# A change to a kernel

A Trainium2 kernel in raw Bass. Each change is traced through the code before it is run; then its result is given, and at the end why.

## The inputs

From the reference program:

~~~python
kernel_name = 'mk_flamingo_gated_d1_seqx_r4_98ec34'
~~~

The reference program's inputs, by name, type and shape:

~~~text
x: float32 [4, 512, 512]
ctx_512: float32 [4, 512, 128]
g_xattn: float32 [1]
g_ffn: float32 [1]
L0_xattn_Wq: float32 [128, 128]
L0_xattn_Wk: float32 [128, 128]
L0_xattn_gamma_raw: float32 []
L0_ffn_router_w: float32 [512, 8]
L0_ffn_gate_up_w: float32 [8, 512, 512]
L0_ffn_down_w: float32 [8, 256, 512]
L0_ffn_shared_gate_w: float32 [512, 256]
L0_ffn_shared_up_w: float32 [512, 256]
L0_ffn_shared_down_w: float32 [256, 512]
~~~

## The kernel

This version passes the check below. Parts that the changes do not touch are left out, as marked.

~~~python
from contextlib import ExitStack
import concourse.bass as bass
from concourse import mybir
F32 = mybir.dt.float32
F16 = mybir.dt.float16
BF16 = mybir.dt.bfloat16
I32 = mybir.dt.int32
U32 = mybir.dt.uint32
U8 = mybir.dt.uint8
I8 = mybir.dt.int8
ALU = mybir.AluOpType
ACT = mybir.ActivationFunctionType
AX_X = mybir.AxisListType.X
P = 128
EPS = 1e-5
TOP_K_RATIO = 0.3
HEADS = 4
BIG = 1e30
COUNTS = 5
Z_START = 0.52
def flamingo_gated_block(nc, x, ctx_in, g_xattn, g_ffn, wq, wk, gamma_raw, router_w, gate_up_w, down_w,
                         sh_gate_w, sh_up_w, sh_down_w, out):
    B, N, D = x.shape
    C = ctx_in.shape[2]
    E, _, F2 = gate_up_w.shape
    I = F2 // 2
    T = B * N
    RT = N // P
    GRP = P // RT
    DC = D // P
    IC = I // P
    CAP = T // P
    COLS = E * CAP
    MT = 2 * T // P + E - 1
    ROW = D + E
    SCALE = 1.0 / (float(C // HEADS) ** 0.5 * HEADS)
    KTH = max(1, int(N * TOP_K_RATIO))
    WIN = 8
    AIM = KTH - WIN / 2 - 0.5
    SHARE = RT // 2
    DENS = N * 0.348
    SAMPLE = N // 2
    STRIDES = (1.1, 0.7, 0.6, 0.3)
    XG = 4
    assert C == P and N == D == 512 and COLS == P and F2 == 512 and RT == 4 and B == 4
    EARLY = -(-(2 * 2 * N - E * (P - 1)) // P)
    PLAN = ((0, EARLY), (EARLY, MT))
    assert EARLY == 9 and MT == 39
    JOBS = ([("S", n) for n in range(2 * RT)] + [("M", t) for t in range(4)]
            + [("S", n) for n in range(2 * RT, 3 * RT)] + [("M", t) for t in range(4, 7)]
            + [("S", n) for n in range(3 * RT, 4 * RT)] + [("M", t) for t in range(7, MT)])
    NJ = len(JOBS)
    def is_m(j):
        return JOBS[j][0] == "M"
    def m_count(j):
        return sum(1 for kind, _ in JOBS[:j] if kind == "M")
    def x_slot(j):
        kind, n = JOBS[j]
        return n % RT if kind == "S" else 2 + n % 2
    def job_of(kind, n):
        return JOBS.index((kind, n))
    def s_count_like(j):
        return sum(1 for k in range(j) if JOBS[k][0] == "S" and k % 2 == j % 2)
    def shared_before(j):
        last = [n for kind, n in JOBS[:j] if kind == "S"]
        return last[-1] if last and j - job_of("S", last[-1]) <= RT else None
    def slot_uses_before(j):
        last = [k for k in range(j) if x_slot(k) == x_slot(j)]
        return last[-1] + 1 if last else 0
    x2_rows = nc.dram_tensor("x2_rows", (T + P, ROW), F32).ap()
    with ExitStack() as stack:
        def sb(name, shape, dt=F32):
            return stack.enter_context(nc.sbuf_tensor(name, shape, dt))
        def sem(name):
            return stack.enter_context(nc.semaphore(name))
        w_gu = sb("w_gu", [P, E * DC * F2])
        w_dn = sb("w_dn", [P, E * IC * D])
        w_shgu = sb("w_shgu", [P, DC, F2])
        w_shdn = sb("w_shdn", [P, IC, D])
        w_rt = sb("w_rt", [P, DC, GRP])
        sim = sb("sim", [P, B, RT, N])
        tmp = sb("tmp", [P, RT, N])
# ... lines 83 to 85 left out
        x2 = sb("x2", [P, RT, D])
        xT = sb("xT", [P, RT, DC, P])
        xg = sb("xg", [P, XG, ROW])
        y_sb = sb("y_sb", [P, 2, D])
# ... lines 90 to 120 left out
        bad = sb("bad", [P, RT + 1], BF16)
        bad_i = sb("bad_i", [1, RT + 1], I32)
        logit = sb("logit", [P, RT, E])
        v8 = sb("v8", [P, RT, 8])
        i8 = sb("i8", [P, RT, 8], U32)
        prob = sb("prob", [P, RT, 2])
        ef = sb("ef", [P, 2, 2, RT])
        oh = sb("oh", [P, 2, 2, RT, E])
        ohp = sb("ohp", [P, 2, RT, E])
        payl = sb("payl", [P, 2, RT, E])
        mask = sb("mask", [P, 2, RT, E], BF16)
        mpre = sb("mpre", [P, 2, RT + 1, E], BF16)
        rsel = sb("rsel", [P, 2, RT, E])
        rank = sb("rank", [P, 2 * RT])
        slot_i = sb("slot_i", [P, 3, 2 * RT], I32)
        tok = sb("tok", [P, B * RT])
        msumx = sb("msumx", [P, COLS], BF16)
        tab_f = sb("tab_f", [P, P])
        unused = sb("unused", [P, MT - EARLY])
        col_v = sb("col_v", [P, 4])
        el_b = sb("el_b", [P, 1], BF16)
        place = sb("place", [P, MT - EARLY])
        part_i = sb("part_i", [P, 3], I32)
        cols = sb("cols", [P, 8])
        part, r_of, e_of, thr_col, spare = cols[:, 0:1], cols[:, 1:2], cols[:, 2:3], cols[:, 3:5], cols[:, 5:6]
        idx = sb("idx", [P, MT], I32)
        etab = sb("etab", [1, MT], I32)
        oh_e = sb("oh_e", [P, MT, E])
        p_t = sb("p_t", [P, XG])
        p_junk = sb("p_junk", [P, XG, E])
        ident = sb("ident", [P, P])
        upper = sb("upper", [P, P], BF16)
        ones = sb("ones", [P, P], BF16)
        iota = sb("iota", [P, P])
        iota8 = iota[:, 0:E]
        f_b = [stack.enter_context(nc.psum_tensor(f"front{n}", [P, 512], F32)) for n in range(2)]
        x_b = stack.enter_context(nc.psum_tensor("turned_x", [P, 512], F32))
        h_b = stack.enter_context(nc.psum_tensor("turned_h", [P, 512], F32))
        y_b = [stack.enter_context(nc.psum_tensor(f"down{n}", [P, 512], F32)) for n in range(2)]
        g_b = [stack.enter_context(nc.psum_tensor(f"gate_up{n}", [P, 512], F32)) for n in range(2)]
        late = w_gu[:, 5 * DC * F2:8 * DC * F2]
        ctxT = [late[:, 0:512], late[:, 1024:1536], late[:, 4096:4608], late[:, 5120:5632]]
        qT = [late[:, 512:1024], late[:, 1536:2048], late[:, 4608:5120], late[:, 5632:6144]]
        ctx_sb = late[:, 2048:4096].rearrange("p (b i c) -> p b i c", b=B, i=RT)
        ones_f = xg[:, 1, 0:P]
        wqk = y_sb[:, 0, 0:2 * C].rearrange("p (a c) -> p a c", a=2)
        mqk = y_sb[:, 1, 0:C]
        logitT = tmp[:, 0, 0:P]
        in_slot = tmp[:, 2, :].bitcast(F16).rearrange("p (n r) -> p n r", r=P)
        in_col = tmp[:, 3, :].bitcast(F16).rearrange("p (n c) -> p n c", c=COLS)
        zeros = xg[:, 0, :]
        ge = ge_words[:, :].bitcast(U8).rearrange("p (i n) -> p i n", i=RT)
        def sim_bank(n):
            if n < 2 * RT:
                return (f_b[0], f_b[1], y_b[0], y_b[1], g_b[0], g_b[1], f_b[0], f_b[1])[n]
            if n < 3 * RT:
                return (y_b[0], y_b[1], g_b[0], g_b[1])[n % RT]
            return x_b
        def rank_bank(b):
            return (x_b if b == 0 else f_b[0])[:, 0:RT * E]
        ctx_loaded = [sem(f"ctx_loaded_{n}") for n in range(B)]
        x_in = [sem(f"x_in_{n}") for n in range(B)]
        wqk_in = sem("wqk_in")
        scal_in = sem("scal_in")
        shw_in = sem("shw_in")
        rtw_in = sem("rtw_in")
        exw_in = sem("exw_in")
        pool_step = sem("pool_step")
        one_ready = sem("one_ready")
        vector_step = sem("vector_step")
        scalar_step = sem("scalar_step")
        const_ready = sem("const_ready")
        zero_ready = sem("zero_ready")
        wide_ready = sem("wide_ready")
        scal_ready = sem("scal_ready")
        gates_bc = sem("gates_bc")
        gates_ready = sem("gates_ready")
        m_ps = sem("m_ps")
        m_ready = sem("m_ready")
        ctxT_ps = sem("ctxT_ps")
        ctxT_ready = sem("ctxT_ready")
        qT_ps = sem("qT_ps")
        qT_ready = sem("qT_ready")
        sim_ps = sem("sim_ps")
        sim_ready = sem("sim_ready")
        ln_in = sem("ln_in")
        ln_out = sem("ln_out")
        pow_in = sem("pow_in")
        pow_out = sem("pow_out")
        affine_in = sem("affine_in")
        affine_out = sem("affine_out")
        probe_ready = sem("probe_ready")
        sign_ready = sem("sign_ready")
        counted = sem("counted")
        below_ready = sem("below_ready")
        top8_ready = sem("top8_ready")
        bad_in = sem("bad_in")
        bad_ps = sem("bad_ps")
        bad_read = sem("bad_read")
        tanh_ready = sem("tanh_ready")
        value_ready = sem("value_ready")
        masked = sem("masked")
        at_ps = sem("at_ps")
        at_used = sem("at_used")
        own_added = sem("own_added")
        pow2_in = sem("pow2_in")
        pow2_out = sem("pow2_out")
        x2_in = sem("x2_in")
        x2_ready = sem("x2_ready")
        x2t_ps = sem("x2t_ps")
        x2t_done = sem("x2t_done")
        logitT_ps = sem("logitT_ps")
        logitT_done = sem("logitT_done")
        logit_ps = sem("logit_ps")
        logit_used = sem("logit_used")
        top2 = sem("top2")
        prob_ready = sem("prob_ready")
        prob_used = sem("prob_used")
        mask_ready = sem("mask_ready")
        rank_ps = sem("rank_ps")
        rank_used = sem("rank_used")
        slot_oh = sem("slot_oh")
        payload = sem("payload")
        msum_ready = sem("msum_ready")
        n_ps = sem("n_ps")
        elig_ready = sem("elig_ready")
        pos_ps = sem("pos_ps")
        place_ready = sem("place_ready")
        table_ps = sem("table_ps")
        table_used = sem("table_used")
        idx_ps = sem("idx_ps")
        plan_ready = sem("plan_ready")
        gu_ps = sem("gu_ps")
        silu_ready = sem("silu_ready")
        h_ready = sem("h_ready")
        ht_ps = sem("ht_ps")
        ht_done = sem("ht_done")
        y_ps = sem("y_ps")
        y_done = sem("y_done")
        gathered = [sem(f"gathered_{n}") for n in range(XG)]
        xt_ps = sem("xt_ps")
        xt_done = sem("xt_done")
        p_ready = sem("p_ready")
        scattered = sem("scattered")
        rows_out = [sem(f"rows_out_{b}") for b in range(B)]
# ... lines 266 to 275 left out
        def _(sp):
            def load_ctx(b):
                sp.dma_start(ctx_sb[:, b], ctx_v[b]).then_inc(ctx_loaded[b], 16)
            def load_x(b):
                if b >= 2:
                    sp.wait_ge(x2_ready, RT * (b - 1))
                    sp.wait_ge(base_out[b - 2], 16)
                sp.dma_start(xs[:, b % 2], x_v[b]).then_inc(x_in[b], 16)
            def load_gu(e):
                if e >= 5:
                    sp.wait_ge(ctxT_ps, B)
                    sp.wait_ge(sim_ps, (2 if e < 7 else 4) * RT)
                sp.dma_start(w_gu[:, e * DC * F2:(e + 1) * DC * F2].rearrange("p (c f) -> p c f", c=DC),
                             gate_up_w[e].rearrange("(c p) f -> p c f", p=P)).then_inc(exw_in, 16)
            def load_dn(e):
                sp.dma_start(w_dn[:, e * IC * D:(e + 1) * IC * D].rearrange("p (c d) -> p c d", c=IC),
                             down_w[e].rearrange("(c p) d -> p c d", p=P)).then_inc(exw_in, 16)
            def store_rows(b):
                sp.wait_ge(x2_ready, RT * (b + 1))
                sp.dma_start(rows_v[b][:, :, 0:D], x2[:, :, :]).then_inc(rows_out[b], 16)
            def store_payload(b):
                sp.wait_ge(payload, b + 1)
                sp.dma_start(rows_v[b][:, :, D:ROW], payl[:, b % 2]).then_inc(payload_out[b], 16)
            def store_base(b):
                sp.wait_ge(at_used, RT * (b + 1))
                sp.dma_start(out_v[b], xs[:, b % 2]).then_inc(base_out[b], 16)
            def load_wqk():
                sp.dma_start(wqk[:, 0], wq).then_inc(wqk_in, 16)
                sp.dma_start(wqk[:, 1], wk).then_inc(wqk_in, 16)
            def load_scalars():
                for n, g in enumerate((g_xattn, g_ffn, gamma_raw)):
                    sp.dma_start(scal[0:1, n:n + 1], g).then_inc(scal_in, 16)
            def load_router():
                sp.wait_ge(wide_ready, 1)
                sp.dma_start(w_rt[:, :, 0:E], router_w.rearrange("(c p) e -> p c e", p=P)).then_inc(rtw_in, 16)
            def load_shared():
                sp.dma_start(w_shgu[:, :, 0:I], sh_gate_w.rearrange("(c p) f -> p c f", p=P)).then_inc(shw_in, 16)
                sp.dma_start(w_shgu[:, :, I:F2], sh_up_w.rearrange("(c p) f -> p c f", p=P)).then_inc(shw_in, 16)
                sp.dma_start(w_shdn[:, :, :], sh_down_w.rearrange("(c p) d -> p c d", p=P)).then_inc(shw_in, 16)
            def store_zeros():
                sp.wait_ge(zero_ready, 1)
                sp.dma_start(x2_rows[T:T + P, :], zeros).then_inc(dummy_out, 16)
                sp.dma_start(out[T:T + P, :], xg[:, 0, 0:D]).then_inc(dummy_out, 16)
            load_scalars()
            load_ctx(0)
            load_wqk()
            load_x(0)
            load_x(1)
            load_ctx(1)
            load_ctx(2)
            load_gu(0)
            load_ctx(3)
            load_dn(0)
            load_gu(1)
            load_shared()
            load_dn(1)
            load_gu(2)
            load_dn(2)
            load_gu(3)
            load_dn(3)
            load_router()
            load_gu(4)
            load_dn(4)
            load_dn(5)
            load_dn(6)
            store_zeros()
            load_dn(7)
            store_base(0)
            load_x(2)
            load_gu(5)
            store_rows(0)
            store_rows(1)
            load_gu(6)
            store_payload(0)
            load_gu(7)
            store_payload(1)
            store_base(1)
            load_x(3)
            store_rows(2)
            store_base(2)
            store_base(3)
            store_payload(2)
            store_rows(3)
            store_payload(3)
            for b in range(B):
                sp.wait_ge(rows_out[b], 16)
                sp.wait_ge(payload_out[b], 16)
                sp.wait_ge(base_out[b], 16)
            sp.wait_ge(dummy_out, 32)
            for m in range(2):
                sp.wait_ge(shared_out[m], 16 * 2 * RT)
            sp.wait_ge(scattered, 16 * MT)
        @block.gpsimd
        def _(pool):
            steps = [0]
            G = nc.gpsimd
            def link(ins):
                steps[0] += 1
                ins.then_inc(pool_step, 1)
                pool.wait_ge(pool_step, steps[0])
            G.memset(ones[:, :], 1.0)
            link(G.memset(ones_f, 1.0))
            G.affine_select(out=ident[:, :], in_=ones_f, compare_op=ALU.is_equal, fill=0.0, base=0,
                            pattern=[[-1, P]], channel_multiplier=1)
            G.affine_select(out=upper[:, :], in_=ones[:, :], compare_op=ALU.is_gt, fill=0.0, base=0,
                            pattern=[[1, P]], channel_multiplier=-1)
            G.memset(half[:, 0], 0.5)
            G.memset(half[:, 1], -0.5)
            G.memset(mpre[:, 0, 0], 0.0)
            G.iota(iota[:, :], [[1, P]], base=0, channel_multiplier=0, allow_small_or_imprecise_dtypes=True)
            G.iota(part, [[0, 1]], base=0, channel_multiplier=1, allow_small_or_imprecise_dtypes=True)
            G.iota(part_i[:, 0:1], [[0, 1]], base=0, channel_multiplier=1)
            G.iota(tok[:, :], [[P, B * RT]], base=1, channel_multiplier=1,
                   allow_small_or_imprecise_dtypes=True).then_inc(const_ready, 1)
            G.memset(w_rt[:, :, :], 0.0).then_inc(wide_ready, 1)
            G.memset(zeros, 0.0).then_inc(zero_ready, 1)
            def root_of_rows(b):
                pool.wait_ge(ln_in, b + 1)
                G.tensor_tensor(lnout[:, b % 2], lnin[:, b % 2], half[:, 1], ALU.pow).then_inc(ln_out, 1)
            def spread(b):
                pool.wait_ge(pow_in, b + 1)
                G.tensor_tensor(dev[:, :], powin[:, :], half[:, 0], ALU.pow).then_inc(pow_out, 1)
            def root_of_mixed(b):
                pool.wait_ge(pow2_in, b + 1)
                G.tensor_tensor(pow2out[:, :], pow2in[:, :], half[:, 1], ALU.pow).then_inc(pow2_out, 1)
            def shared(j):
                n = JOBS[j][1]
                pool.wait_ge(y_done, j + 1)
                pool.wait_ge(base_out[n // RT], 16)
                G.dma_start(out_v[n // RT][:, n % RT], y_sb[:, j % 2], accum_op=ALU.add).then_inc(shared_out[j % 2], 16)
            def gather(t):
                if t == 0:
                    pool.wait_ge(plan_ready, 1)
                    for b in range(2):
                        pool.wait_ge(rows_out[b], 16)
                        pool.wait_ge(payload_out[b], 16)
                    pool.wait_ge(dummy_out, 32)
                if t == EARLY:
                    pool.wait_ge(plan_ready, 2)
                    for b in range(2, B):
                        pool.wait_ge(rows_out[b], 16)
                        pool.wait_ge(payload_out[b], 16)
                if t >= XG:
                    pool.wait_ge(xt_ps, t - XG + 1)
                    pool.wait_ge(p_ready, t - XG + 1)
                G.indirect_dma_start(out=xg[:, t % XG, :], out_offset=None,
                                     in_=x2_rows[0:2 * N, :] if t < EARLY else x2_rows[:, :],
                                     in_offset=bass.IndirectOffsetOnAxis(ap=idx[:, t:t + 1], axis=0)
                                     ).then_inc(gathered[t % XG], 16)
            def scatter(t):
                j = job_of("M", t)
                pool.wait_ge(y_done, j + 1)
                if t == 0:
                    for m in range(2):
                        pool.wait_ge(shared_out[m], 16 * RT)
                else:
                    pool.wait_ge(scattered, 16 * t)
                if t == EARLY:
                    for m in range(2):
                        pool.wait_ge(shared_out[m], 16 * 2 * RT)
                G.indirect_dma_start(out=out[0:2 * N, :] if t < EARLY else out[:, :],
                                     out_offset=bass.IndirectOffsetOnAxis(ap=idx[:, t:t + 1], axis=0),
                                     in_=y_sb[:, j % 2, :], in_offset=None, compute_op=ALU.add
                                     ).then_inc(scattered, 16)
            root_of_rows(0)
            spread(0)
            root_of_rows(1)
            spread(1)
            root_of_mixed(0)
            spread(2)
            shared(0)
            root_of_mixed(1)
            shared(1)
# ... lines 449 to 484 left out
            shared(22)
            for t in range(7, MT):
                if t + XG < MT:
                    gather(t + XG)
                scatter(t)
        @block.scalar
        def _(act):
            A = nc.scalar
            values, logits = [0], [0]
            def turned_ctx(b):
                act.wait_ge(ctxT_ps, b + 1)
                A.copy(ctxT[b], x_b[:, :]).then_inc(ctxT_ready, 1)
            def turned_q(b):
                act.wait_ge(qT_ps, b + 1)
                A.copy(qT[b], h_b[:, :]).then_inc(qT_ready, 1)
            def sim_of(b, i):
                n = RT * b + i
                act.wait_ge(sim_ps, n + 1)
                A.copy(sim[:, b, i], sim_bank(n)[:, :]).then_inc(sim_ready, 1)
            def sign(b, k):
                act.wait_ge(probe_ready, (COUNTS - 1) * b + k + 1)
                for i in range(SHARE, RT):
                    ins = A.activation(junk[:, i - SHARE], sim[:, b, i], ACT.Sign, scale=-1.0,
                                       bias=probe[:, k, i:i + 1], accum_out=sgn[:, k, i:i + 1])
                ins.then_inc(sign_ready, 1)
            def value(b, tiles):
                if 0 in tiles:
                    values[0] += 1
                for i in tiles:
                    if i >= 2:
                        act.wait_ge(top8_ready, RT * b + i + 1)
                    elif b:
                        act.wait_ge(masked, RT * (b - 1) + i + 1)
                        if logits[0]:
                            act.wait_ge(logit_ps, logits[0])
                    act.wait_ge(sim_ready, RT * b + i + 1)
                    A.activation(tmp[:, i], sim[:, b, i], ACT.Tanh, scale=0.5 * SCALE).then_inc(tanh_ready, 1)
                for i in tiles:
                    act.wait_ge(tanh_ready, RT * b + i + 1)
                    A.activation(tmp[:, i], tmp[:, i], ACT.Identity, bias=1.0).then_inc(value_ready, 1)
            def affine(b):
                act.wait_ge(affine_in, b + 1)
                for i in range(RT):
                    A.activation(xs[:, b % 2, i], xs[:, b % 2, i], ACT.Identity, scale=xmul[:, i:i + 1],
                                 bias=xadd[:, i:i + 1]).then_inc(affine_out, 1)
            def normal(b, i):
                if i == 0:
                    act.wait_ge(x2_in, b + 1)
                    if b:
                        act.wait_ge(rows_out[b - 1], 16)
                        act.wait_ge(x2t_ps, RT * b)
                A.activation(x2[:, i], xs[:, b % 2, i], ACT.Identity, scale=pow2out[:, i:i + 1],
                             bias=x2add[:, i:i + 1]).then_inc(x2_ready, 1)
            def turned_x2(b, i):
                n = RT * b + i
                act.wait_ge(x2t_ps, n + 1)
                uses = slot_uses_before(job_of("S", n))
                if uses:
                    act.wait_ge(gu_ps, uses)
                if b:
                    act.wait_ge(logitT_ps, b)
                A.copy(xT[:, i], f_b[i % 2][:, :].rearrange("p (c t) -> p c t", c=DC)).then_inc(x2t_done, 1)
            def turned_logits(b):
                act.wait_ge(logitT_ps, b + 1)
                act.wait_ge(masked, RT * (values[0] - 1) + 1)
                if b:
                    act.wait_ge(logit_ps, b)
                logits[0] += 1
                A.copy(logitT, (x_b if b == 0 else f_b[0])[:, 0:P]).then_inc(logitT_done, 1)
            def probs(b):
                act.wait_ge(top2, b + 1)
                if b:
                    act.wait_ge(prob_used, b)
                A.activation(prob[:, :, :], v8[:, :, 0:2], ACT.Tanh, scale=0.5).then_inc(prob_ready, 1)
            def silu_of(j):
                act.wait_ge(gu_ps, j + 1)
                if j:
                    act.wait_ge(h_ready, j)
                if is_m(j):
                    t = JOBS[j][1]
                    act.wait_ge(p_ready, t + 1)
                    A.activation(silu[:, :], g_b[j % 2][:, 0:I], ACT.Silu,
                                 scale=p_t[:, t % XG:t % XG + 1]).then_inc(silu_ready, 1)
                else:
                    A.activation(silu[:, :], g_b[j % 2][:, 0:I], ACT.Silu).then_inc(silu_ready, 1)
            def turned_h(j):
                act.wait_ge(ht_ps, m_count(j) + 1)
                if j >= 2:
                    act.wait_ge(y_ps, j - 1)
                A.copy(hT[:, j % 2], h_b[:, 0:I].rearrange("p (c t) -> p c t", c=IC)).then_inc(ht_done, 1)
            def turned_rows(t):
                j = job_of("M", t)
                act.wait_ge(xt_ps, t + 1)
                act.wait_ge(gu_ps, slot_uses_before(j))
                before = shared_before(j)
                if before is not None:
                    act.wait_ge(logitT_ps, before // RT + 1)
                A.copy(xT[:, x_slot(j)], x_b[:, :].rearrange("p (c t) -> p c t", c=DC)).then_inc(xt_done, 1)
            def y_of(j):
                act.wait_ge(y_ps, j + 1)
                if j >= 2:
                    if is_m(j - 2):
                        act.wait_ge(scattered, 16 * m_count(j - 1))
                    else:
                        act.wait_ge(shared_out[j % 2], 16 * s_count_like(j))
                A.activation(y_sb[:, j % 2], y_b[j % 2][:, :], ACT.Copy, scale=gates[:, 1:2]).then_inc(y_done, 1)
            act.wait_ge(scal_in, 48)
            A.activation(scal_t[0:1, 3:4], scal[0:1, 0:1], ACT.Silu)
# ... lines 593 to 702 left out
            turned_logits(2)
            sign(3, 3)
            y_of(10)
            turned_h(11)
            silu_of(13)
            affine(3)
            value(3, (0, 1))
            turned_rows(4)
            silu_of(14)
            silu_of(15)
            y_of(11)
            y_of(12)
            turned_rows(5)
            value(3, (2, 3))
            silu_of(16)
            y_of(13)
            y_of(14)
            y_of(15)
            probs(2)
            turned_rows(6)
            silu_of(17)
            turned_h(16)
            silu_of(18)
            normal(3, 0)
            normal(3, 1)
            turned_x2(3, 0)
            normal(3, 2)
            turned_h(17)
            normal(3, 3)
            y_of(16)
            turned_x2(3, 1)
            turned_x2(3, 2)
            turned_x2(3, 3)
            turned_h(18)
            silu_of(19)
            turned_logits(3)
            y_of(17)
            probs(3)
            silu_of(20)
            y_of(18)
            y_of(19)
            turned_rows(7)
            silu_of(21)
            silu_of(22)
            y_of(20)
            turned_rows(8)
            silu_of(23)
            silu_of(24)
            turned_rows(9)
            turned_h(23)
            y_of(21)
            turned_rows(10)
            turned_h(24)
            y_of(22)
            silu_of(25)
            y_of(23)
            turned_rows(11)
            silu_of(26)
            turned_h(25)
            y_of(24)
            turned_h(26)
            y_of(25)
            for j in range(27, NJ):
                silu_of(j)
                if j + 1 < NJ:
                    turned_rows(JOBS[j + 1][1])
                y_of(j - 1)
                turned_h(j)
            y_of(54)
        @block.tensor
        def _(pe):
            TE = nc.tensor
            def weights_product():
                pe.wait_ge(wqk_in, 32)
                TE.matmul(g_b[0][:, 0:C], wqk[:, 0], wqk[:, 1], start=True, stop=True).then_inc(m_ps, 1)
            def spread_gates():
                pe.wait_ge(scal_ready, 1)
                pe.wait_ge(const_ready, 1)
                TE.matmul(g_b[1][:, 0:3], ones_f[0:1, :], scal_t[0:1, 0:3], start=True, stop=True).then_inc(gates_bc, 1)
            def turn_ctx(b):
                pe.wait_ge(ctx_loaded[b], 16)
                if b == 0:
                    pe.wait_ge(const_ready, 1)
                for i in range(RT):
                    mm = TE.transpose(x_b[:, i * P:(i + 1) * P], ctx_sb[:, b, i], ident[:, :])
                mm.then_inc(ctxT_ps, 1)
            def turn_q(b):
                pe.wait_ge(ctxT_ready, b + 1)
                if b == 0:
                    pe.wait_ge(m_ready, 1)
                TE.matmul(h_b[:, :], mqk, ctxT[b], start=True, stop=True).then_inc(qT_ps, 1)
            def sim_tile(b, i):
                n = RT * b + i
                pe.wait_ge(qT_ready, b + 1)
                TE.matmul(sim_bank(n)[:, :], qT[b][:, i * P:(i + 1) * P], ctxT[b], start=True, stop=True).then_inc(sim_ps, 1)
            def check_search(b):
                pe.wait_ge(bad_in, b + 1)
                TE.matmul(f_b[1][0:1, 0:RT + 1], ones[:, 0:1], bad[:, :], start=True, stop=True).then_inc(bad_ps, 1)
            def turn_a(b, i):
                if i == 0:
                    pe.wait_ge(masked, RT * (b + 1))
                for j in range(RT):
                    mm = TE.matmul(f_b[i % 2][:, j * P:(j + 1) * P], sim[:, b, j, i * P:(i + 1) * P], ident[:, :],
                                   is_transpose=True, start=(j == 0), stop=(b > 0 and j == RT - 1), skip_group_check=True)
                if b == 0:
                    mm = TE.matmul(f_b[i % 2][:, :], ident[:, :], sim[:, b, i], start=False, stop=True,
                                   skip_group_check=True)
                mm.then_inc(at_ps, 1)
            def turn_x2(b, i):
                pe.wait_ge(x2_ready, RT * b + i + 1)
                for c in range(DC):
                    mm = TE.transpose(f_b[i % 2][:, c * P:(c + 1) * P], x2[:, i, c * P:(c + 1) * P], ident[:, :])
                mm.then_inc(x2t_ps, 1)
            def route(b):
                if b == 0:
                    pe.wait_ge(rtw_in, 16)
                pe.wait_ge(x2t_done, RT * (b + 1))
                bank = x_b if b == 0 else f_b[0]
                for c in range(DC):
                    for i in range(RT):
                        mm = TE.matmul(bank[i * GRP:(i + 1) * GRP, 0:P], w_rt[:, c, :], xT[:, i, c, :],
                                       start=(c == 0), stop=(c == DC - 1))
                mm.then_inc(logitT_ps, 1)
            def turn_logits(b):
                pe.wait_ge(logitT_done, b + 1)
                mm = TE.transpose((x_b if b == 0 else f_b[1])[:, 0:P], logitT, ident[:, :])
                mm.then_inc(logit_ps, 1)
            def rank_pairs(b):
                pe.wait_ge(mask_ready, b + 1)
                dst = rank_bank(b)
                TE.matmul(dst, upper[:, :], mask[:, b % 2].rearrange("p i e -> p (i e)"), start=True, stop=False)
                TE.matmul(dst, ones[:, :], mpre[:, b % 2, 0:RT].rearrange("p i e -> p (i e)"), start=False,
                          stop=True).then_inc(rank_ps, 1)
            def table(b):
                pe.wait_ge(slot_oh, b + 1)
                for n in range(2 * RT):
                    mm = TE.matmul(f_b[0][:, 0:P], in_col[:, n], in_slot[:, n], start=(n == 0), stop=(n == 2 * RT - 1))
                mm.then_inc(table_ps, 1)
            def count_pairs(g):
                pe.wait_ge(msum_ready, g + 1)
                TE.matmul(f_b[1][:, 0:1], msumx[:, :], ones[:, 0:1], start=True, stop=True).then_inc(n_ps, 1)
            def order_columns(g):
                pe.wait_ge(elig_ready, g + 1)
                TE.matmul(f_b[1][:, 0:1], upper[:, :], el_b[:, :], start=True, stop=True).then_inc(pos_ps, 1)
            def name_rows(g):
                lo, hi = PLAN[g]
                pe.wait_ge(place_ready, g + 1)
                pe.wait_ge(table_used, 2 * g + 2)
                TE.matmul(f_b[1][:, 0:hi - lo], tab_f[:, :], place[:, 0:hi - lo], start=True, stop=True)
                TE.matmul(f_b[1][:, 64:64 + hi - lo], e_of.to_broadcast([P, P]), place[:, 0:hi - lo], start=True,
                          stop=True).then_inc(idx_ps, 1)
            experts = {}
            def load_expert(t):
                if t == 0:
                    pe.wait_ge(plan_ready, 1)
                if t == EARLY:
                    pe.wait_ge(plan_ready, 2)
                experts[t] = pe.value_load(etab[0:1, t:t + 1], min_val=0, max_val=E - 1)
            def turn_rows(t):
                load_expert(t)
                pe.wait_ge(gathered[t % XG], 16 * (t // XG + 1))
                if t:
                    pe.wait_ge(xt_done, t)
                for c in range(DC):
                    mm = TE.transpose(x_b[:, c * P:(c + 1) * P], xg[:, t % XG, c * P:(c + 1) * P], ident[:, :])
                mm.then_inc(xt_ps, 1)
            def up(j):
                kind, n = JOBS[j]
                if j >= 2:
                    pe.wait_ge(h_ready, j - 1)
                if kind == "S":
                    pe.wait_ge(x2t_done, n + 1)
                    if n == 0:
                        pe.wait_ge(shw_in, 48)
                else:
                    pe.wait_ge(xt_done, n + 1)
                    if n == 0:
                        pe.wait_ge(exw_in, 2 * 16 * E)
                if kind == "S":
                    for f in range(F2 // P):
                        for c in range(DC):
                            mm = TE.matmul(g_b[j % 2][:, f * P:(f + 1) * P], w_shgu[:, c, f * P:(f + 1) * P],
                                           xT[:, x_slot(j), c], start=(c == 0), stop=(c == DC - 1))
                else:
                    for c in range(DC):
                        mm = TE.matmul(g_b[j % 2][:, :], xT[:, x_slot(j), c],
                                       w_gu[:, bass.ds(experts[n] * (DC * F2) + c * F2, F2)], start=(c == 0),
                                       stop=(c == DC - 1))
                mm.then_inc(gu_ps, 1)
            def turn_h(j):
                pe.wait_ge(h_ready, j + 1)
                if m_count(j):
                    pe.wait_ge(ht_done, m_count(j))
                for c in range(IC):
                    mm = TE.transpose(h_b[:, c * P:(c + 1) * P], h[:, c * P:(c + 1) * P], ident[:, :])
                mm.then_inc(ht_ps, 1)
            def down(j):
                kind, n = JOBS[j]
                if kind == "S":
                    pe.wait_ge(h_ready, j + 1)
                else:
                    pe.wait_ge(ht_done, m_count(j) + 1)
                if j >= 2:
                    pe.wait_ge(y_done, j - 1)
                for c in range(IC):
                    if kind == "S":
                        w = w_shdn[:, c, :]
                    else:
                        w = w_dn[:, bass.ds(experts[n] * (IC * D) + c * D, D)]
                    mm = TE.matmul(y_b[j % 2][:, :], hT[:, j % 2, c], w, start=(c == 0), stop=(c == IC - 1))
                mm.then_inc(y_ps, 1)
            spread_gates()
            turn_ctx(0)
            weights_product()
            turn_q(0)
            sim_tile(0, 0)
            sim_tile(0, 1)
            sim_tile(0, 2)
            turn_ctx(1)
            sim_tile(0, 3)
            pe.wait_ge(ctxT_ready, 2)
            turn_ctx(2)
            turn_q(1)
            sim_tile(1, 0)
            turn_q(2)
            pe.wait_ge(gates_ready, 1)
            sim_tile(1, 1)
            pe.wait_ge(sim_ready, 1)
            sim_tile(1, 2)
            turn_ctx(3)
            pe.wait_ge(sim_ready, 2)
            sim_tile(1, 3)
            pe.wait_ge(sim_ready, 3)
            sim_tile(2, 0)
            pe.wait_ge(sim_ready, 4)
            sim_tile(2, 1)
            pe.wait_ge(sim_ready, 5)
            sim_tile(2, 2)
            pe.wait_ge(sim_ready, 6)
            sim_tile(2, 3)
            turn_q(3)
            pe.wait_ge(sim_ready, 8)
            check_search(0)
            sim_tile(3, 0)
            turn_a(0, 0)
            pe.wait_ge(bad_read, 1)
            turn_a(0, 1)
            pe.wait_ge(at_used, 1)
            turn_a(0, 2)
            pe.wait_ge(at_used, 2)
            turn_a(0, 3)
            pe.wait_ge(sim_ready, 13)
            sim_tile(3, 1)
            pe.wait_ge(at_used, 3)
            turn_x2(0, 0)
            pe.wait_ge(at_used, 4)
            turn_x2(0, 1)
            up(0)
            pe.wait_ge(x2t_done, 1)
            turn_x2(0, 2)
            pe.wait_ge(x2t_done, 2)
            turn_x2(0, 3)
            pe.wait_ge(sim_ready, 14)
            route(0)
            check_search(1)
            up(1)
            down(0)
            turn_a(1, 0)
            turn_logits(0)
            pe.wait_ge(bad_read, 2)
            turn_a(1, 1)
            down(1)
            pe.wait_ge(at_used, 5)
            turn_a(1, 2)
            pe.wait_ge(at_used, 6)
            turn_a(1, 3)
            up(2)
            up(3)
            pe.wait_ge(at_used, 7)
            turn_x2(1, 0)
            pe.wait_ge(logit_used, 1)
            rank_pairs(0)
            pe.wait_ge(at_used, 8)
            turn_x2(1, 1)
            down(2)
            pe.wait_ge(x2t_done, 5)
            turn_x2(1, 2)
            pe.wait_ge(x2t_done, 6)
            turn_x2(1, 3)
            pe.wait_ge(rank_used, 1)
            sim_tile(3, 2)
            route(1)
            turn_logits(1)
            up(4)
            pe.wait_ge(logit_used, 2)
            count_pairs(0)
            rank_pairs(1)
            down(3)
            pe.wait_ge(sim_ready, 15)
            sim_tile(3, 3)
            order_columns(0)
            pe.wait_ge(rank_used, 2)
            table(0)
            up(5)
            up(6)
            pe.wait_ge(table_used, 1)
            table(1)
            down(4)
            name_rows(0)
            up(7)
            down(5)
            down(6)
            pe.wait_ge(sim_ready, 16)
            turn_rows(0)
            check_search(2)
            turn_rows(1)
# ... lines 1019 to 1132 left out
        def _(dve):
            steps = [0]
            tables = [0]
            V = nc.vector
            def link(ins):
                steps[0] += 1
                ins.then_inc(vector_step, 1)
                dve.wait_ge(vector_step, steps[0])
            def columns():
                link(V.tensor_scalar(part_i[:, 1:2], part_i[:, 0:1], CAP.bit_length() - 1, None, ALU.logical_shift_right))
                link(V.tensor_scalar(part_i[:, 2:3], part_i[:, 0:1], CAP - 1, None, ALU.bitwise_and))
                link(V.tensor_copy(r_of, part_i[:, 2:3]))
                V.tensor_copy(e_of, part_i[:, 1:2])
                V.tensor_scalar(thr_col[:, 0:1], r_of, float(P), float(P), ALU.mult, ALU.add)
                V.tensor_scalar(thr_col[:, 1:2], r_of, float(P), 1.0, ALU.mult, ALU.add)
                V.tensor_scalar(spare, part, float(T + 1), None, ALU.add)
            def row_stats(b):
                dve.wait_ge(x_in[b], 16)
                for i in range(RT):
                    ins = V.bn_stats(statx[:, i], xs[:, b % 2, i])
                link(ins)
                row_spread(b)
            def row_spread(b):
                for i in range(RT):
                    ins = V.bn_aggr(mvx[:, b % 2, i], statx[:, i])
                link(ins)
                V.tensor_scalar(lnin[:, b % 2], mvx[:, b % 2, :, 1], EPS, None, ALU.add).then_inc(ln_in, 1)
            def row_affine(b):
                dve.wait_ge(ln_out, b + 1)
                if b:
                    dve.wait_ge(affine_out, RT * b)
                link(V.tensor_scalar(xmul[:, :], lnout[:, b % 2], c12[:, 0:1], None, ALU.mult))
                link(V.scalar_tensor_tensor(xadd[:, :], mvx[:, b % 2, :, 0], -1.0, xmul[:, :], ALU.mult, ALU.mult))
                V.tensor_scalar(xmul[:, :], xmul[:, :], 1.0, None, ALU.add).then_inc(affine_in, 1)
            def sim_stats(b):
                for i in range(RT):
                    dve.wait_ge(sim_ready, RT * b + i + 1)
                    ins = V.bn_stats(stats[:, i], sim[:, b, i, 0:SAMPLE])
                link(ins)
                for i in range(RT):
                    ins = V.bn_aggr(mvs[:, i], stats[:, i])
                link(ins)
                V.tensor_copy(mean[:, :], mvs[:, :, 0])
                V.tensor_scalar(powin[:, :], mvs[:, :, 1], 1e-30, None, ALU.max).then_inc(pow_in, 1)
            def first_probe(b):
                dve.wait_ge(pow_out, b + 1)
                V.scalar_tensor_tensor(probe[:, 0], dev[:, :], Z_START, mean[:, :], ALU.mult,
                                       ALU.add).then_inc(probe_ready, 1)
                V.tensor_scalar(stride[:, 0:SHARE], dev[:, 0:SHARE], 1.0 / DENS, None, ALU.mult)
                link(V.tensor_scalar(stride[:, SHARE:RT], dev[:, SHARE:RT], -0.5 / DENS, None, ALU.mult))
            def count(b, k):
                dve.wait_ge(probe_ready, (COUNTS - 1) * b + k + 1)
                for i in range(SHARE):
                    ins = V.tensor_scalar(ge[:, i], sim[:, b, i], probe[:, k, i:i + 1], None, ALU.is_ge, ALU.add,
                                          accum_out=cnt[:, k, i:i + 1])
                link(ins)
            def move(b, k):
                V.scalar_tensor_tensor(u[:, 0, 0:SHARE], cnt[:, k, 0:SHARE], AIM, stride[:, 0:SHARE], ALU.subtract, ALU.mult)
                dve.wait_ge(sign_ready, (COUNTS - 1) * b + k + 1)
                link(V.scalar_tensor_tensor(u[:, 0, SHARE:RT], sgn[:, k, SHARE:RT], N - 2 * AIM, stride[:, SHARE:RT],
                                            ALU.subtract, ALU.mult))
                ins = V.scalar_tensor_tensor(probe[:, k + 1], u[:, 0], STRIDES[k], probe[:, k], ALU.mult, ALU.add)
                if k + 1 < COUNTS - 1:
                    ins.then_inc(probe_ready, 1)
                else:
                    link(ins)
            def last_count(b):
                k = COUNTS - 1
                for i in range(RT):
                    V.tensor_scalar(ge[:, i], sim[:, b, i], probe[:, k, i:i + 1], None, ALU.is_ge, ALU.add,
                                    accum_out=cnt[:, k, i:i + 1]).then_inc(counted, 1)
                dve.wait_ge(counted, RT * (b + 1))
                V.tensor_scalar(u[:, 2], cnt[:, k], -1.0, float(KTH - 1), ALU.mult, ALU.add)
                link(V.tensor_scalar(u[:, 1], cnt[:, k], float(KTH - WIN), None, ALU.is_lt))
                V.scalar_tensor_tensor(bad[:, 0:RT], cnt[:, k], float(KTH), u[:, 1], ALU.is_ge, ALU.add,
                                       accum_out=bad[:, RT:RT + 1]).then_inc(bad_in, 1)
            def best_below(b):
# ... lines 1210 to 1213 left out
                for j in range(0, RT, 2):
                    for i in (j, j + 1):
                        if j:
                            dve.wait_ge(top8_ready, RT * b + i - 1)
                        V.scalar_tensor_tensor(tmp[:, 2 + i % 2], ge[:, i], -BIG, sim[:, b, i], ALU.mult,
                                               ALU.add).then_inc(below_ready, 1)
                    for i in (j, j + 1):
                        dve.wait_ge(below_ready, RT * b + i + 1)
                        V.max(top8[:, i], tmp[:, 2 + i % 2]).then_inc(top8_ready, 1)
            def threshold(b):
                dve.wait_ge(top8_ready, RT * (b + 1))
                for i in range(RT):
                    ins = V.scalar_tensor_tensor(sel8[:, i], iota8, u[:, 2, i:i + 1], top8[:, i],
                                                 ALU.is_equal, ALU.mult, accum_out=thr[:, i:i + 1])
                link(ins)
            def check_search(b):
                dve.wait_ge(bad_ps, b + 1)
                ps_bad = f_b[1][0:1, 0:RT + 1]
                V.tensor_copy(bad_i[:, 0:RT + 1], ps_bad).then_inc(bad_read, 1)
                dve.wait_ge(bad_read, b + 1)
                unfinished = dve.value_load(bad_i[0:1, RT:RT + 1])
                with dve.If(unfinished > 0):
                    for i in range(RT):
                        unfinished_tile = dve.value_load(bad_i[0:1, i:i + 1])
                        with dve.If(unfinished_tile > 0):
                            V.tensor_copy(ge_words[:, :], sim[:, b, i])
                            dve.drain()
                            with dve.Fori(0, (KTH - 1) // WIN) as _:
                                V.max(top8[:, i], ge_words[:, :])
                                dve.drain()
                                V.match_replace(ge_words[:, :], top8[:, i], ge_words[:, :], -3e38)
                                dve.drain()
                            V.max(top8[:, i], ge_words[:, :])
                            dve.drain()
                            V.tensor_copy(thr[:, i:i + 1], top8[:, i, (KTH - 1) % WIN:(KTH - 1) % WIN + 1])
                            dve.drain()
            def mask_sim(b):
                for i in range(RT):
                    dve.wait_ge(value_ready, RT * b + i + 1)
                    V.scalar_tensor_tensor(sim[:, b, i], sim[:, b, i], thr[:, i:i + 1], tmp[:, i],
                                           ALU.is_ge, ALU.mult).then_inc(masked, 1)
# ... lines 1255 to 1279 left out
            def normal_in(b):
                dve.wait_ge(pow2_out, b + 1)
                V.scalar_tensor_tensor(x2add[:, :], mv2[:, :, 0], -1.0, pow2out[:, :], ALU.mult, ALU.mult).then_inc(x2_in, 1)
            def pick_experts(b):
# ... lines 1284 to 1298 left out
                for k in range(2):
                    ins = V.tensor_tensor(oh[:, q, k], ef[:, q, k].unsqueeze(2).to_broadcast([P, RT, E]),
                                          iota8.unsqueeze(1).to_broadcast([P, RT, E]), ALU.is_equal)
                link(ins)
                link(V.tensor_tensor(mask[:, q], oh[:, q, 0], oh[:, q, 1], ALU.add))
# ... lines 1304 to 1314 left out
            def weigh_experts(b):
# ... lines 1316 to 1318 left out
                for k in range(2):
                    ins = V.tensor_tensor(ohp[:, k], oh[:, q, k], prob[:, :, k].unsqueeze(2).to_broadcast([P, RT, E]), ALU.mult)
                ins.then_inc(prob_used, 1)
                dve.wait_ge(prob_used, b + 1)
# ... lines 1323 to 1338 left out
            def one_hots(b):
# ... lines 1340 to 1342 left out
                tables[0] += 1
                every = iota[:, :].unsqueeze(1).to_broadcast([P, 2 * RT, P])
                V.tensor_tensor(in_col[:, :], every, slot_i[:, 2].unsqueeze(2).to_broadcast([P, 2 * RT, P]), ALU.is_equal)
                link(V.tensor_tensor(in_slot[:, :], every, slot_i[:, 1].unsqueeze(2).to_broadcast([P, 2 * RT, P]),
                                     ALU.is_equal))
                for k in range(2):
                    half_k = in_slot[:, k * RT:(k + 1) * RT]
                    ins = V.tensor_tensor(half_k, half_k, tok[:, b * RT:(b + 1) * RT].unsqueeze(2).to_broadcast([P, RT, P]),
                                          ALU.mult)
                ins.then_inc(slot_oh, 1)
            def add_table(b):
                dve.wait_ge(table_ps, b + 1)
                ps = f_b[0][:, 0:P]
                if b == 0:
                    V.tensor_copy(tab_f[:, :], ps).then_inc(table_used, 1)
                else:
                    dve.wait_ge(table_used, b)
                    if b >= 2:
                        dve.wait_ge(idx_ps, 1)
                    V.tensor_tensor(tab_f[:, :], tab_f[:, :], ps, ALU.add).then_inc(table_used, 1)
            def sum_pairs(g):
                q = (2 * g + 1) % 2
                dve.wait_ge(mask_ready, 2 * g + 2)
                V.tensor_copy(msumx[:, :].rearrange("p (e r) -> p e r", e=E),
                              mpre[:, q, RT].unsqueeze(2).to_broadcast([P, E, CAP])).then_inc(msum_ready, 1)
            def choose_columns(g):
                dve.wait_ge(n_ps, g + 1)
                if g == 0:
                    link(V.tensor_scalar(col_v[:, 0:1], f_b[1][:, 0:1], thr_col[:, 0:1], None, ALU.is_ge))
                else:
                    link(V.scalar_tensor_tensor(col_v[:, 0:1], f_b[1][:, 0:1], thr_col[:, 1:2], col_v[:, 2:3],
                                                ALU.is_ge, ALU.mult))
                V.tensor_copy(el_b[:, :], col_v[:, 0:1]).then_inc(elig_ready, 1)
# ... lines 1376 to 1387 left out
            def read_plan(g):
                lo, hi = PLAN[g]
                dve.wait_ge(idx_ps, g + 1)
                link(V.tensor_scalar(unused[:, 0:hi - lo], f_b[1][:, 0:hi - lo], 0.0, spare, ALU.is_equal, ALU.mult))
                V.scalar_tensor_tensor(idx[:, lo:hi], f_b[1][:, 0:hi - lo], 1.0, unused[:, 0:hi - lo], ALU.subtract, ALU.add)
                V.tensor_copy(etab[:, lo:hi], f_b[1][0:1, 64:64 + hi - lo])
                V.tensor_tensor(oh_e[:, lo:hi], f_b[1][:, 64:64 + hi - lo].unsqueeze(2).to_broadcast([P, hi - lo, E]),
                                iota8.unsqueeze(1).to_broadcast([P, hi - lo, E]), ALU.is_equal).then_inc(plan_ready, 1)
                dve.wait_ge(plan_ready, g + 1)
            def weight_of(t):
                r = t % XG
                dve.wait_ge(gathered[r], 16 * (t // XG + 1))
                if t >= XG:
                    dve.wait_ge(h_ready, job_of("M", t - XG) + 1)
                V.scalar_tensor_tensor(p_junk[:, r], xg[:, r, D:ROW], 1.0, oh_e[:, t],
                                       ALU.mult, ALU.mult, accum_out=p_t[:, r:r + 1]).then_inc(p_ready, 1)
            def gate(j):
                dve.wait_ge(silu_ready, j + 1)
                if is_m(j):
                    t = JOBS[j][1]
                    dve.wait_ge(p_ready, t + 1)
                    if t:
                        dve.wait_ge(ht_ps, t)
                    V.scalar_tensor_tensor(h[:, :], g_b[j % 2][:, I:F2], p_t[:, t % XG:t % XG + 1], silu[:, :],
                                           ALU.mult, ALU.mult).then_inc(h_ready, 1)
                else:
                    if j >= 2:
                        dve.wait_ge(y_ps, j - 1)
                    V.tensor_tensor(hT[:, j % 2].rearrange("p c t -> p (c t)"), g_b[j % 2][:, I:F2], silu[:, :],
                                    ALU.mult).then_inc(h_ready, 1)
            dve.wait_ge(m_ps, 1)
# ... lines 1419 to 1429 left out
            first_probe(0)
            count(0, 0)
            move(0, 0)
            count(0, 1)
            move(0, 1)
            count(0, 2)
            move(0, 2)
            count(0, 3)
            move(0, 3)
            last_count(0)
# ... lines 1440 to 1444 left out
            first_probe(1)
            count(1, 0)
            move(1, 0)
            row_affine(1)
            count(1, 1)
            move(1, 1)
            add_adjacency(0)
            count(1, 2)
            move(1, 2)
            sim_stats(2)
            count(1, 3)
            normal_in(0)
            move(1, 3)
# ... lines 1458 to 1465 left out
            add_adjacency(1)
            count(2, 0)
            normal_in(1)
            pick_experts(0)
# ... lines 1470 to 1476 left out
            sum_pairs(0)
            count(2, 1)
            move(2, 1)
            weigh_experts(1)
            choose_columns(0)
            rank_tokens(1)
            count(2, 2)
            move(2, 2)
            add_table(0)
            gate(4)
            one_hots(1)
            count(2, 3)
            move(2, 3)
            add_table(1)
# ... lines 1491 to 1514 left out
            normal_in(2)
            count(3, 0)
            move(3, 0)
            row_stats(3)
            count(3, 1)
            gate(11)
            row_affine(3)
            move(3, 1)
            count(3, 2)
            gate(12)
            weight_of(6)
            move(3, 2)
            count(3, 3)
            move(3, 3)
            last_count(3)
# ... lines 1530 to 1565 left out
            for j in range(25, NJ):
                gate(j)
                t = JOBS[j][1]
                if t + 2 < MT:
                    weight_of(t + 2)
_INS = ["x", "ctx_512", "g_xattn", "g_ffn", "L0_xattn_Wq", "L0_xattn_Wk", "L0_xattn_gamma_raw", "L0_ffn_router_w",
        "L0_ffn_gate_up_w", "L0_ffn_down_w", "L0_ffn_shared_gate_w", "L0_ffn_shared_up_w", "L0_ffn_shared_down_w"]
def kernel(**inputs):
    import numpy as _np
    import concourse.bacc as _bacc
    from concourse import mybir as _mybir
    from concourse.bass_utils import run_bass_kernel_spmd as _run
    nc = _bacc.Bacc("TRN2", target_bir_lowering=False, num_devices=1)
    arrays, args = {}, []
    for name in _INS:
# ... lines 1581 to 1584 left out
        args.append(nc.dram_tensor(f"in_{name}_dram", a.shape, _mybir.dt.from_np(a.dtype), kind="ExternalInput").ap())
    b, n, d = inputs["x"].shape
    out = nc.dram_tensor("out_dram", (b * n + 128, d), _mybir.dt.from_np(_np.dtype("float32")), kind="ExternalOutput").ap()
# ... lines 1588 to 1591 left out
~~~

## The check

Each version is built for the chip and then run in the instruction-level simulator with its race detector on. The run must end, and the outputs must be finite and agree with the reference within bounds. A version can fail by a data race, a semaphore race, a deadlock, NaN or inf, wrong values, a read of memory that it has not written, or a refusal by the build. The simulator fills memory that was never written with NaN and refuses most reads of bytes that still belong to an earlier tile.

## Change 1, to the kernel above

~~~diff
--- before.py
+++ after.py
@@ -857,7 +857,9 @@
                     pe.wait_ge(plan_ready, 1)
                 if t == EARLY:
                     pe.wait_ge(plan_ready, 2)
-                experts[t] = pe.value_load(etab[0:1, t:t + 1], min_val=0, max_val=E - 1)
+                tt = min(t, MT - 4)
+                _, vs = nc.values_load_multi_w_load_instructions(etab[0:1, tt:tt + 4], engines=[mybir.EngineType.PE], min_val=0, max_val=E - 1, skip_runtime_bounds_check_because="built on the chip")
+                experts[t] = vs[t - tt]
             def turn_rows(t):
                 load_expert(t)
                 pe.wait_ge(gathered[t % XG], 16 * (t // XG + 1))
@@ -886,7 +888,7 @@
                 else:
                     for c in range(DC):
                         mm = TE.matmul(g_b[j % 2][:, :], xT[:, x_slot(j), c],
-                                       w_gu[:, bass.ds(experts[n] * (DC * F2) + c * F2, F2)], start=(c == 0),
+                                       w_gu[:, c * F2:E * DC * F2][:, bass.ds(experts[n], F2)], start=(c == 0),
                                        stop=(c == DC - 1))
                 mm.then_inc(gu_ps, 1)
             def turn_h(j):
~~~

### Trace

1. Hunk 1 is in `load_expert(t)`. One `value_load` of `etab[0:1, t:t + 1]` becomes a four-column load of `etab[0:1, tt:tt + 4]` with `tt = min(t, MT - 4)`, on PE only, and `experts[t]` becomes `vs[t - tt]`. Hunk 2 is in `up(j)`, kind M. The moving operand was `w_gu` at `experts[n] * (DC * F2) + c * F2`. It is now `w_gu[:, c * F2:E * DC * F2]` sliced again by `bass.ds(experts[n], F2)`. No semaphore, bank or allocation changes.

2. Indices of hunk 1: MT = 39, so MT - 4 = 35. For t = 0, tt = 0, columns 0..3, value 0. For t = 20, columns 20..23, value 0. For t = 36, tt = 35, value 1. For t = 38, columns 35..38, value 3. No trip leaves `etab`'s 39 columns, and `vs[t - tt]` is always column t.

3. Are all four columns written when read? `read_plan(0)` writes `etab[:, 0:9]`, and `read_plan(1)` writes 9..38. The wait in `load_expert` is `plan_ready` 1 for t = 0 and 2 only at t = EARLY = 9. For t = 5 the columns are 5..8, which are written. For t = 6 they are 6..9, for t = 7 they are 7..10, and for t = 8 they are 8..11. Column 9 and above belong to the second plan. In the printed PE order, `turn_rows(0)` and `turn_rows(1)` follow `name_rows(0)`. The places of `turn_rows(6)`, `turn_rows(7)`, `turn_rows(8)` and `name_rows(1)` lie in lines left out. The extra columns may therefore still be unwritten. They reach only `vs[1]`..`vs[3]`, which no code uses for those t. The call carries `skip_runtime_bounds_check_because`, so no runtime bounds check is requested on them.

4. Can those early reads race with `read_plan(1)`? Its write comes after `dve.wait_ge(idx_ps, g + 1)`, which the PE matmul of `name_rows(1)` increments. A load earlier than that matmul in the PE stream is ahead of the write. A load between `name_rows(1)` and the `plan_ready` 2 wait would be unordered with it. The deciding calls are not printed, so a race or unwritten read is possible but is not shown.

5. Does `etab` hold the expert number or a scaled offset? `name_rows` multiplies `e_of.to_broadcast([P, P])` by `place`. `e_of` is a copy of `part_i[:, 1:2]`, which is the partition index shifted right by `CAP.bit_length() - 1`. CAP = 2048 / 128 = 16, so the shift is 4 and the values are 0..7. `read_plan` copies this to `etab` unscaled, and `oh_e` compares the same values with `iota8`. The load states the range 0..E - 1. So `experts[n]` is 0..7.

6. Offsets of hunk 2: DC = 4 and F2 = 512, so one expert occupies 2048 elements. For expert 5 and c = 1, the old start was 5 * 2048 + 512 = 10752. The new base slice starts at 512 and the dynamic start adds 5, giving 517. Could the inner slice carry a stride of 2048? `w_gu` is declared `[P, E * DC * F2]`, a flat row, and the inner slice has unit step. Its width is 16384 - 512 and nothing groups it by expert. The multiplication is lost.

7. Effect per expert: expert 0 reads its own chunks exactly. Expert 1 with c = 0 reads 1..512 instead of 2048..2559, which is expert 0's matrix shifted by one column. The last chunk with expert 7 ends at 1536 + 7 + 512 = 2055, inside the row. All these bytes are loaded, since M job 0 waits for `exw_in` 2 * 16 * 8 = 256. No NaN or bounds failure arises here, and the output stays 512 fp32 columns in one bank.

8. Does a later line compensate? `down(j)` still uses `experts[n] * (IC * D) + c * D`, so the down weights are the right expert's while gate and up come from expert 0's area. `weight_of` scales by the token's true probability. `scatter(t)` adds these rows into `out`. With eight experts, most routed pairs receive a product of unrelated weights, finite and far off.

9. Engine legality: the four-column load reads SBUF int32 on partition 0, and the matmul operand is still SBUF with unit step. Register demand rises by up to three unused values per load. `experts[t]` is needed only until its `down`, so nothing printed shows exhaustion. The Trainium skill does not say how many registers exist.

10. Weighing: the missing factor DC * F2 corrupts every tile of experts 1 to 7 on every schedule. The early read of `etab` columns 9..11 is the second fault. It could surface as an unwritten read or a race, but its values are unused and its ordering rests on unseen lines. The forecast is a run that ends with finite outputs that disagree with the reference.

Verdict before the run: it gives wrong values (chance of passing: 3 in 100).

### Result

The version read memory that it had not written, or went out of bounds.

~~~text
RuntimeError: Attempt to read data for sbuf tensor etab (id: 76) accessed memory that's partially uninitialized
~~~

## Trying a fix

Step 3 found it: the message's `etab` is the four-column load, whose windows at t = 6, 7, 8 pass column 8. Each window must end inside its own plan, so `tt` needs the plan's limit. Step 6's lost factor `DC * F2` is restored too.

~~~diff
--- before.py
+++ after.py
@@ -858,5 +858,5 @@
                 if t == EARLY:
                     pe.wait_ge(plan_ready, 2)
-                tt = min(t, MT - 4)
+                tt = min(t, (EARLY if t < EARLY else MT) - 4)
                 _, vs = nc.values_load_multi_w_load_instructions(etab[0:1, tt:tt + 4], engines=[mybir.EngineType.PE], min_val=0, max_val=E - 1, skip_runtime_bounds_check_because="built on the chip")
                 experts[t] = vs[t - tt]
@@ -889,5 +889,5 @@
                     for c in range(DC):
                         mm = TE.matmul(g_b[j % 2][:, :], xT[:, x_slot(j), c],
-                                       w_gu[:, c * F2:E * DC * F2][:, bass.ds(experts[n], F2)], start=(c == 0),
+                                       w_gu[:, c * F2:E * DC * F2][:, bass.ds(experts[n] * (DC * F2), F2)], start=(c == 0),
                                        stop=(c == DC - 1))
                 mm.then_inc(gu_ps, 1)
~~~

For t below 9 the window starts at most at 5 and ends by column 8, written before `plan_ready` 1. Later windows follow `plan_ready` 2. The scaled start puts expert 5, c = 1 back at 10752; expert 7's largest start, 14336 plus 512, is exactly the 14848 columns of the c = 3 slice. Register demand of the extra values is the remaining risk, and the failing version was already built with them. A pass is likely. Chance of passing: 90 in 100.

The patched version passed the check.

The passing run confirms the two edits together; neither was run alone, and the patched version was not run on a chip. The window limit cures the early read, and the product gives each expert its own gate and up weights. The four-column load and the nested slice both stay. No wait was added and no overlap given up. `down` already carried its factor and needs no change.

## Why change 1 failed

The rule comes from the check's text: a version can fail by a read of memory that it has not written; here the load reads all four columns of its window, used or not. Before the change each load took only its own column, behind the fitting `plan_ready` wait.

The early order is visible on the scalar engine. `turned_rows(6)` stands before `normal(3, 0)`, which feeds the last batch's routing, and `name_rows(1)` waits for `table_used` 4. A chip would not be harmed by this read: only `vs[0]` is used. The lost expert factor would give wrong values there.

The trace in hindsight. Steps 3 and 4 reached the place and stopped: "a race or unwritten read is possible but is not shown". They took the unseen PE calls as deciding. For t = 6 the printed scalar stream decides, since `turned_rows(6)` waits for `xt_ps` 7, which `turn_rows(6)` gives after its load. `JOBS` also puts M tiles 4..6 before the last shared tiles.

Step 3 further leaned on the values being unused and the bounds check being skipped, but the checker objects to the read itself. Step 10 then ranked the read second, although it stops the run before any output is compared.

Steps 5 to 7 hold on recount. Step 8 is loose where it places all the gate and up reads in "expert 0's area": at c = 3, expert e also takes the first e columns of expert 1. The lost factor is real in the code, and the failing run had already executed the faulty slice. `turn_rows(5)` waits for `xt_done` 5, and `turned_rows(4)` stands after `silu_of(13)`, which waits for `gu_ps` 14, so the gate and up matmuls of M tiles 0 to 3 come before the load for t = 6. The run stopped before their effect on the outputs was compared.

To carry over. When a one-element load is widened over a table filled in stages, find the first trip whose extra elements cross the stage boundary, and use the waits of the other engines to place it before or after the second fill. An unused value still counts as a read for this checker.
